# A change to a kernel

A Trainium2 kernel in raw Bass. Each change is traced through the code before it is run; then its result is given, and at the end why.

## The inputs

From the reference program:

~~~python
kernel_name = 'mk_flamingo_gated_d2_seqx_r8_1dc51c'
~~~

The reference program's inputs, by name, type and shape:

~~~text
x: float32 [4, 256, 128]
ctx_1024: float32 [4, 256, 128]
g_xattn: float32 [2]
g_ffn: float32 [2]
L0_xattn_Wq: float32 [128, 128]
L0_xattn_Wk: float32 [128, 128]
L0_xattn_Wv: float32 [128, 128]
L0_xattn_gru_wih: float32 [384, 128]
L0_xattn_gru_whh: float32 [384, 128]
L0_xattn_gru_bih: float32 [384]
L0_xattn_gru_bhh: float32 [384]
L0_xattn_slot_norm_w: float32 [128]
L0_xattn_input_norm_w: float32 [128]
L0_ffn_gate_w: float32 [8, 128]
L0_ffn_We: float32 [8, 128, 128]
L1_xattn_Wq: float32 [128, 64]
L1_xattn_bq: float32 [64]
L1_xattn_Wk: float32 [128, 64]
L1_xattn_bk: float32 [64]
L1_xattn_Wv: float32 [128, 64]
L1_xattn_bv: float32 [64]
L1_xattn_Wo: float32 [1024, 128]
L1_xattn_bo: float32 [128]
L1_ffn_W1: float32 [8, 128, 512]
L1_ffn_b1: float32 [8, 512]
L1_ffn_W2: float32 [8, 512, 128]
L1_ffn_b2: float32 [8, 128]
L1_ffn_Wr: float32 [128, 8]
L1_ffn_br: float32 [8]
~~~

## The kernel

This version passes the check below. Parts that the changes do not touch are left out, as marked.

~~~python
import concourse.bass as bass
from concourse import mybir
from contextlib import ExitStack
def flamingo_gated_two_layer_kernel(
    nc: bass.Bass,
    x_in: bass.AP, ctx_in: bass.AP, g_xattn: bass.AP, g_ffn: bass.AP,
    a0_Wq: bass.AP, a0_Wk: bass.AP, a0_Wv: bass.AP,
    gru_wih: bass.AP, gru_whh: bass.AP, gru_bih: bass.AP, gru_bhh: bass.AP,
    slot_norm_w: bass.AP, input_norm_w: bass.AP,
    f0_gate_w: bass.AP, f0_We: bass.AP,
    a1_Wq: bass.AP, a1_bq: bass.AP, a1_Wk: bass.AP, a1_bk: bass.AP,
    a1_Wv: bass.AP, a1_bv: bass.AP, a1_Wo: bass.AP, a1_bo: bass.AP,
    f1_W1: bass.AP, f1_b1: bass.AP, f1_W2: bass.AP, f1_b2: bass.AP,
    f1_Wr: bass.AP, f1_br: bass.AP,
    out: bass.AP,
):
    f32 = mybir.dt.float32
    f32r = mybir.dt.float32r
    u32 = mybir.dt.uint32
    ALU = mybir.AluOpType
    ACT = mybir.ActivationFunctionType
    AX_X = mybir.AxisListType.X
    B, S, D = x_in.shape
    T = B * S
    P = 128
    NT = T // P
    HT = NT // 2
    HW = HT * P
    BH = B // 2
    MT = S // P
    G3 = 3
    NE = f0_We.shape[0]
    DH = a1_Wq.shape[1]
    NHEAD = a1_Wo.shape[0] // DH
    HID = f1_W1.shape[2]
    NC = HID // P
    ITERS = 3
    SCALE = float(D) ** -0.5
    QSCALE = float(DH) ** -0.5
    RMS_EPS, LN_EPS = 1e-6, 1e-5
    R_BIH, R_BHH, R_SW, R_IW = 0, 3, 6, 7
    NROW_A = 8
    R_BQ, R_BK, R_BV, R_B1 = 0, 1, 2, 3
    R_B2 = R_B1 + NE * NC
    R_GW = R_B2 + NE
    NROW = R_GW + NE
# ... lines 47 to 52 left out
    with ctx:
        def sb(name, shape, dt=f32):
            return ctx.enter_context(nc.sbuf_tensor(name, shape, dt))
        def sem(name):
            return ctx.enter_context(nc.semaphore(name))
        ident = sb("ident", [P, P])
        neg_half = sb("neg_half", [P, NT])
        ones = sb("ones", [P, 1])
        iota8 = sb("iota8", [P, NE])
        rows_a = sb("rows_a", [NROW_A, P])
        vec_a = sb("vec_a", [P, NROW_A])
# ... lines 64 to 70 left out
        bq_s = sb("bq_s", [DH, 1])
# ... lines 72 to 76 left out
        pn_tok = sb("pn_tok", [P, NT, D])
        pnT = sb("pnT", [P, T])
        kqT = sb("kqT", [P, T])
        wq0 = sb("wq0", [P, D])
        wk0 = sb("wk0", [P, D])
        wv0 = sb("wv0", [P, D])
        wih = sb("wih", [P, G3, D])
        whh = sb("whh", [P, G3, D])
        mq = sb("mq", [P, D])
        wihT = sb("wihT", [P, G3 * D])
        whhT = sb("whhT", [P, G3 * D])
        gxw = sb("gxw", [P, G3 * D])
# ... lines 89 to 109 left out
        slots = sb("slots", [P, T])
        sq = sb("sq", [P, T])
        sn = sb("sn", [P, T])
        mse = sb("mse", [P, NT])
        rst = sb("rst", [P, NT])
        neg_max = sb("neg_max", [P, NT])
        row_sum = sb("row_sum", [P, NT])
        row_inv = sb("row_inv", [P, NT])
        E = sb("E", [P, NT, S])
        pv = sb("pv", [P, NT, D + 1])
        su = sb("su", [P, NT])
        siv = sb("siv", [P, NT])
        upd_tok = sb("upd_tok", [P, NT, D])
        updT = sb("updT", [P, T])
        tr = sb("tr", [P, T])
        tz = sb("tz", [P, T])
        rg = sb("rg", [P, T])
        t1 = sb("t1", [P, T])
        t2 = sb("t2", [P, T])
        nn = sb("nn", [P, T])
        dd = sb("dd", [P, T])
# ... lines 131 to 136 left out
        pT1 = [rg, dd]
# ... lines 138 to 165 left out
        NH = 4
# ... lines 167 to 170 left out
        PS = ctx.enter_context(nc.psum_tensor("PS", [P, 8, 512], f32))
        SC = PS[:, 0:4, :].rearrange("p (h b) c -> p h b c", h=2)
        R_, Z_, XN_, HN_ = 4, 5, 6, 7
        gates_dram = nc.dram_tensor("gates_dram", [NE, T], f32, kind="Internal").ap()
        ld_wv0 = sem("ld_wv0")
        ld_x, ld_c, ld_rows, ld_gate = sem("ld_x"), sem("ld_c"), sem("ld_rows"), sem("ld_gate")
        ld_qkv0, ld_gru, ld_a1, ld_f0 = sem("ld_qkv0"), sem("ld_gru"), sem("ld_a1"), sem("ld_f0")
# ... lines 178 to 181 left out
        vecA_ps, vecA_ready = sem("vecA_ps"), sem("vecA_ready")
# ... lines 183 to 185 left out
        mq_ps, mq_ready, wT_ps, wT_ready, gxw_ps, gxw_ready = (sem(n) for n in (
            "mq_ps", "mq_ready", "wT_ps", "wT_ready", "gxw_ps", "gxw_ready"))
        css_ready, cse_ready, crs_ready, pn_ready = sem("css_ready"), sem("cse_ready"), sem("crs_ready"), sem("pn_ready")
        pnT_ps, pnT_ready, kq_ps, kq_ready = sem("pnT_ps"), sem("pnT_ready"), sem("kq_ps"), sem("kq_ready")
# ... lines 190 to 198 left out
        slots_ready, sq_ready, ms_ps, mse_ready, rst_ready, rb_ps, sn_ready = (sem(n) for n in (
            "slots_ready", "sq_ready", "ms_ps", "mse_ready", "rst_ready", "rb_ps", "sn_ready"))
        score_ps, max_ready, exp_ready, pv_ready, upd_ps, upd_tok_ready, updT_ps, updT_ready = (sem(n) for n in (
            "score_ps", "max_ready", "exp_ready", "pv_ready", "upd_ps", "upd_tok_ready", "updT_ps", "updT_ready"))
        gr_ps, gn_ps, gz_ps, tr_ready, tz_ready, cand_in, cand_ready = (sem(n) for n in (
            "gr_ps", "gn_ps", "gz_ps", "tr_ready", "tz_ready", "cand_in", "cand_ready"))
        dve_step, dve_loop, res_ready = sem("dve_step"), sem("dve_loop"), sem("res_ready")
# ... lines 206 to 215 left out
        def cols(h):
            return slice(h * HW, (h + 1) * HW)
        def tiles(h):
            return slice(h * HT, (h + 1) * HT)
        def tiled(ap, n=HT):
            return ap.rearrange("p (t d) -> p t d", t=n)
        def row(v):
            return v.rearrange("(a d) -> a d", a=1)
# ... lines 224 to 281 left out
        def _(pool):
# ... lines 283 to 285 left out
            pool.memset(neg_half[:, :], -0.5).then_inc(consts, 1)
# ... lines 287 to 298 left out
            def slot_rstd(n, h):
                pool.wait_ge(mse_ready, n)
                pool.tensor_tensor(rst[:, tiles(h)], mse[:, tiles(h)], neg_half[:, 0:HT],
                                   ALU.pow).then_inc(rst_ready, 1)
# ... lines 303 to 307 left out
            pool.tensor_tensor(we0l[:, :, :], we0[:, :, :], we0h[:, :, :].bitcast(f32), ALU.subtract).then_inc(we0_ready, 1)
            pool.tensor_tensor(wrl[:, :], wr1[:, :], wrh[:, :].bitcast(f32), ALU.subtract).then_inc(we0_ready, 1)
            def slot_trip(it):
                slot_rstd(2 * it + 2, 1)
                slot_rstd(2 * it + 3, 0)
            slot_trip(0)
# ... lines 314 to 322 left out
            def token_rstd(k):
                for h in range(2):
                    pool.wait_ge(ln_var[k], h + 1)
                    pool.tensor_tensor(rs[:, k, tiles(h)], ve[:, k, tiles(h)], neg_half[:, 0:HT],
                                       ALU.pow).then_inc(ln_rstd[k], 1)
# ... lines 328 to 359 left out
        def _(act):
# ... lines 361 to 376 left out
            for h, bank in ((0, HN_), (1, R_)):
                act.wait_ge(kq_ps, h + 1)
                act.activation(kqT[:, cols(h)], PS[:, bank, :], ACT.Copy,
                               scale=vec_a[:, R_SW:R_SW + 1]).then_inc(kq_ready, 1)
            for n, (bank, dst) in enumerate(((XN_, whhT), (Z_, wihT))):
                act.wait_ge(wT_ps, n + 1)
                act.activation(dst[:, :], PS[:, bank, 0:G3 * D], ACT.Copy).then_inc(wT_ready, 1)
            def square_slots(n, h):
                act.wait_ge(slots_ready, n)
                act.activation(sq[:, cols(h)], slots[:, cols(h)], ACT.Square).then_inc(sq_ready, 1)
            def slot_exp(n, h):
                act.wait_ge(max_ready, n)
                for j in range(HT):
                    t = h * HT + j
                    last = act.activation(E[:, t, :], SC[:, h, j // MT, (j % MT) * S:(j % MT + 1) * S],
                                          ACT.Exp, bias=neg_max[:, t:t + 1], accum_out=row_sum[:, t:t + 1])
                last.then_inc(exp_ready, 1)
            def copy_updates(n, h):
                act.wait_ge(updT_ps, n)
                act.activation(updT[:, cols(h)], PS[:, XN_, :], ACT.Copy).then_inc(updT_ready, 1)
            def gates(n, h):
                act.wait_ge(gr_ps, n)
                act.activation(tr[:, cols(h)], PS[:, R_, :], ACT.Tanh, scale=0.5,
                               bias=b_gate[:, 0:1]).then_inc(tr_ready, 1)
                act.wait_ge(gz_ps, n)
                act.activation(tz[:, cols(h)], PS[:, Z_, :], ACT.Tanh, scale=0.5,
                               bias=b_gate[:, 1:2]).then_inc(tz_ready, 1)
                act.wait_ge(cand_in, n)
                act.activation(nn[:, cols(h)], t2[:, cols(h)], ACT.Tanh,
                               bias=vec_a[:, R_BIH + 2:R_BIH + 3]).then_inc(cand_ready, 1)
            act.wait_ge(bias_ready, 1)
            def slot_trip(it):
                square_slots(2 * it + 2, 1)
                slot_exp(2 * it + 1, 0)
                copy_updates(2 * it + 1, 0)
                slot_exp(2 * it + 2, 1)
                gates(2 * it + 1, 0)
                copy_updates(2 * it + 2, 1)
                square_slots(2 * it + 3, 0)
                gates(2 * it + 2, 1)
            slot_trip(0)
# ... lines 418 to 428 left out
            def norm_high(k, h):
                act.wait_ge(ln_back[k], h + 1)
                act.activation(xh[:, cols(h)], PS[:, 2 * h + 1, :], ACT.Copy).then_inc(xh_ready, 1)
            def keys1(h):
                act.wait_ge(kT1_ps, h + 1)
                act.activation(kT1[:, cols(h)], PS[0:DH, 6 + h, :], ACT.Identity,
                               bias=vec[0:DH, R_BK:R_BK + 1]).then_inc(kT1_ready, 1)
            def values1(n, h):
                act.wait_ge(vo1_ps, n)
                act.activation(vo1[:, tiles(h), :], tiled(PS[:, 4 + h, :]), ACT.Copy,
                               scale=tg[:, 1:2]).then_inc(vo1_ready, 1)
# ... lines 440 to 490 left out
        def _(dve):
            steps = [0]
            def link(ins):
                steps[0] += 1
                ins.then_inc(dve_step, 1)
                dve.wait_ge(dve_step, steps[0])
            def ln_stats(k, h):
                for j in range(HT):
                    last = dve.bn_stats(st[:, k, h * HT + j, :], x_tok[:, h * HT + j, :])
                link(last)
                for j in range(HT):
                    last = dve.bn_aggr(mv[:, k, h * HT + j, :], st[:, k, h * HT + j, :])
                link(last)
                dve.tensor_scalar_add(ve[:, k, tiles(h)], mv[:, k, tiles(h), 1], LN_EPS).then_inc(ln_var[k], 1)
            def ln_normalise(k, h):
                dve.wait_ge(ln_rstd[k], h + 1)
                for j in range(HT):
                    t = h * HT + j
                    last = dve.tensor_scalar(xn_tok[:, t, :], x_tok[:, t, :], mv[:, k, t, 0:1], rs[:, k, t:t + 1],
                                             ALU.subtract, ALU.mult)
                last.then_inc(ln_norm[k], 1)
            def norm_low(k, h, n):
                dve.wait_ge(xh_ready, n)
                dve.tensor_tensor(xl[:, cols(h)], PS[:, 2 * h + 1, :], xh[:, cols(h)].bitcast(f32),
                                  ALU.subtract).then_inc(xl_ready, 1)
# ... lines 516 to 534 left out
            dve.tensor_scalar_mul(b_gate[:, :], b_sum[:, :], 0.5).then_inc(bias_ready, 1)
            def slot_ms(n, h):
                dve.wait_ge(ms_ps, n)
                dve.tensor_scalar(mse[:, tiles(h)], SC[:, h, 0, 0:HT], 1.0 / D, RMS_EPS,
                                  ALU.mult, ALU.add).then_inc(mse_ready, 1)
            def slot_norm(n, h):
                dve.wait_ge(rb_ps, n)
                dve.tensor_tensor(sn[:, cols(h)], SC[:, h, 1, :], slots[:, cols(h)], ALU.mult).then_inc(sn_ready, 1)
            slot_ms(1, 0)
            slot_norm(1, 0)
            dve.wait_ge(gxw_ps, 1)
            dve.tensor_scalar(gxw[:, :], PS[:, R_, 0:G3 * D], vec_a[:, R_IW:R_IW + 1], None,
                              ALU.mult).then_inc(gxw_ready, 1)
            LOOP_STEPS = 2 * 7
            def slot_trip(it):
                k = [0]
                def loop_link(ins):
                    k[0] += 1
                    ins.then_inc(dve_loop, 1)
                    dve.wait_ge(dve_loop, LOOP_STEPS * it + k[0])
                def slot_max(n, h):
                    dve.wait_ge(score_ps, n)
                    dve.tensor_reduce(neg_max[:, tiles(h)], SC[:, h, :, :].rearrange("p b (m k) -> p (b m) k", m=MT),
                                      AX_X, ALU.max, negate=True).then_inc(max_ready, 1)
                def slot_values(n, h):
                    dve.wait_ge(exp_ready, n)
                    loop_link(dve.reciprocal(row_inv[:, tiles(h)], row_sum[:, tiles(h)]))
                    inv = row_inv[:, tiles(h)].rearrange("p (t a) -> p t a", a=1)
                    dve.tensor_copy(pv[:, tiles(h), D:D + 1], inv)
                    dve.tensor_tensor(pv[:, tiles(h), 0:D], pn_tok[:, tiles(h), :],
                                      inv.to_broadcast([P, HT, D]), ALU.mult).then_inc(pv_ready, 1)
                def scale_updates(n, h):
                    dve.wait_ge(upd_ps, n)
                    u = SC[:, h, :, 0:MT * (D + 1)].rearrange("p b (t c) -> p b t c", c=D + 1)
                    s_u = su[:, tiles(h)].rearrange("p (b t a) -> p b t a", b=BH, a=1)
                    loop_link(dve.tensor_scalar_add(s_u, u[:, :, :, D:D + 1], RMS_EPS))
                    loop_link(dve.reciprocal(siv[:, tiles(h)], su[:, tiles(h)]))
                    dve.tensor_tensor(upd_tok[:, tiles(h), :].rearrange("p (b t) d -> p b t d", b=BH),
                                      u[:, :, :, 0:D],
                                      siv[:, tiles(h)].rearrange("p (b t a) -> p b t a", b=BH, a=1)
                                      .to_broadcast([P, BH, MT, D]), ALU.mult).then_inc(upd_tok_ready, 1)
                def candidate(n, h):
                    c = cols(h)
                    dve.wait_ge(tr_ready, n)
                    loop_link(dve.tensor_scalar(rg[:, c], tr[:, c], 0.5, 0.5, ALU.mult, ALU.add))
                    dve.wait_ge(gn_ps, n)
                    loop_link(dve.scalar_tensor_tensor(t1[:, c], PS[:, HN_, :], vec_a[:, R_BHH + 2:R_BHH + 3],
                                                       rg[:, c], ALU.add, ALU.mult))
                    dve.tensor_tensor(t2[:, c], PS[:, XN_, :], t1[:, c], ALU.add).then_inc(cand_in, 1)
                def new_slots(n, h):
                    c = cols(h)
                    dve.wait_ge(cand_ready, n)
                    loop_link(dve.tensor_tensor(dd[:, c], slots[:, c], nn[:, c], ALU.subtract))
                    loop_link(dve.scalar_tensor_tensor(t1[:, c], tz[:, c], 1.0, dd[:, c], ALU.add, ALU.mult))
                    dve.scalar_tensor_tensor(slots[:, c], t1[:, c], 0.5, nn[:, c],
                                             ALU.mult, ALU.add).then_inc(slots_ready, 1)
                slot_max(2 * it + 1, 0)
                slot_values(2 * it + 1, 0)
                slot_ms(2 * it + 2, 1)
                scale_updates(2 * it + 1, 0)
                slot_norm(2 * it + 2, 1)
                slot_max(2 * it + 2, 1)
                slot_values(2 * it + 2, 1)
                candidate(2 * it + 1, 0)
                new_slots(2 * it + 1, 0)
                scale_updates(2 * it + 2, 1)
                slot_ms(2 * it + 3, 0)
                slot_norm(2 * it + 3, 0)
                candidate(2 * it + 2, 1)
                new_slots(2 * it + 2, 1)
                assert k[0] == LOOP_STEPS
            slot_trip(0)
# ... lines 607 to 628 left out
            def per_tile(ap, h):
                return ap[:, tiles(h)].rearrange("p (t a) -> p t a", a=1).to_broadcast([P, HT, NE])
# ... lines 631 to 714 left out
            def gate_output(n, s, h, first=False):
                y = PS[:, 4 + 2 * s + h, :]
                dst = acc if first else ygated
                dve.scalar_tensor_tensor(dst[:, cols(h)], y, b2s[s][:, 0:1], wbc[s][:, cols(h)],
                                         ALU.add, ALU.mult).then_inc(y1_gated, 1)
                if not first:
                    dve.wait_ge(y1_gated, 2 * n - 1 + h)
                    dve.tensor_tensor(acc[:, cols(h)], acc[:, cols(h)], ygated[:, cols(h)],
                                      ALU.add).then_inc(y1_added, 1)
# ... lines 724 to 747 left out
        def _(pe):
            def transposes(bank, src, h):
                for j in range(HT):
                    last = pe.transpose(bank[:, j * P:(j + 1) * P], src(h * HT + j), ident[:, :])
                return last
# ... lines 753 to 755 left out
            pe.wait_ge(ld_rows_a, 16 * len(row_loads_a))
            pe.transpose(PS[:, HN_, 0:NROW_A], rows_a[:, :], ident[0:NROW_A, 0:NROW_A]).then_inc(vecA_ps, 1)
            for h in range(2):
                pe.wait_ge(ln_norm[0], h + 1)
                transposes(PS[:, 2 * h, :], lambda t: xn_tok[:, t, :], h).then_inc(ln_back[0], 1)
            for h in range(2):
                pe.wait_ge(pn_ready, h + 1)
                transposes(PS[:, 2 * h + 1, :], lambda t: pn_tok[:, t, :], h).then_inc(pnT_ps, 1)
            def slot_ms(n, h):
                pe.wait_ge(sq_ready, n)
                for j in range(HT):
                    t = h * HT + j
                    last = pe.matmul(SC[:, h, 0, j:j + 1], sq[:, t * P:(t + 1) * P], ones[:, :], start=True, stop=True)
                last.then_inc(ms_ps, 1)
            def slot_rstd_rows(n, h):
                pe.wait_ge(rst_ready, n)
                for j in range(HT):
                    t = h * HT + j
                    last = pe.transpose(SC[:, h, 1, j * P:(j + 1) * P], rst[:, t:t + 1].to_broadcast([P, P]), ident[:, :])
                last.then_inc(rb_ps, 1)
            slot_ms(1, 0)
            pe.wait_ge(ld_gru, 32)
            for n, (bank, w) in enumerate(((XN_, whh), (Z_, wih))):
                for g in range(G3):
                    last = pe.transpose(PS[:, bank, g * D:(g + 1) * D], w[:, g, :], ident[:, :])
                last.then_inc(wT_ps, 1)
            pe.wait_ge(pnT_ready, 1)
            slot_rstd_rows(1, 0)
            pe.wait_ge(mq_ready, 1)
            pe.wait_ge(vecA_ready, 1)
            for h, bank in ((0, HN_), (1, R_)):
                pe.wait_ge(pnT_ready, h + 1)
                pe.matmul(PS[:, bank, :], mq[:, :], pnT[:, cols(h)], start=True, stop=True).then_inc(kq_ps, 1)
            pe.wait_ge(kq_ready, 2)
            pe.wait_ge(wT_ready, 2)
            pe.wait_ge(ld_wv0, 16)
            pe.matmul(PS[:, R_, 0:G3 * D], wv0[:, :], wihT[:, :], start=True, stop=True).then_inc(gxw_ps, 1)
            def slot_scores(n, h):
                pe.wait_ge(sn_ready, n)
                for j in range(HT):
                    t = h * HT + j
                    b = t // MT
                    last = pe.matmul(SC[:, h, j // MT, (j % MT) * S:(j % MT + 1) * S], kqT[:, t * P:(t + 1) * P],
                                     sn[:, b * S:(b + 1) * S], start=True, stop=True)
                last.then_inc(score_ps, 1)
            def slot_updates(n, h):
                pe.wait_ge(pv_ready, n)
                for b in range(BH):
                    for kt in range(MT):
                        for m in range(MT):
                            t = h * HT + b * MT + m
                            last = pe.matmul(SC[:, h, b, kt * (D + 1):(kt + 1) * (D + 1)],
                                             E[:, t, kt * P:(kt + 1) * P], pv[:, t, :],
                                             start=(m == 0), stop=(m == MT - 1))
                last.then_inc(upd_ps, 1)
            def updates_to_columns(n, h):
                pe.wait_ge(upd_tok_ready, n)
                pe.wait_ge(cand_in, n - 1)
                transposes(PS[:, XN_, :], lambda t: upd_tok[:, t, :], h).then_inc(updT_ps, 1)
            def state_gates(n, h, gates):
                c = cols(h)
                if R_ in gates:
                    pe.wait_ge(slots_ready, n)
                    pe.wait_ge(tr_ready, n - 1)
                    pe.matmul(PS[:, R_, :], whhT[:, 0:D], slots[:, c], start=True, stop=False)
                if Z_ in gates:
                    pe.wait_ge(tz_ready, n - 1)
                    pe.matmul(PS[:, Z_, :], whhT[:, D:2 * D], slots[:, c], start=True, stop=False)
                if HN_ in gates:
                    pe.wait_ge(cand_in, n - 1)
                    pe.matmul(PS[:, HN_, :], whhT[:, 2 * D:3 * D], slots[:, c], start=True, stop=True)
            def update_reset(n, h):
                pe.wait_ge(updT_ready, n)
                pe.matmul(PS[:, R_, :], gxw[:, 0:D], updT[:, cols(h)], start=False, stop=True).then_inc(gr_ps, 1)
            def update_rest(n, h):
                c = cols(h)
                pe.matmul(PS[:, XN_, :], gxw[:, 2 * D:3 * D], updT[:, c], start=True, stop=True).then_inc(gn_ps, 1)
                pe.matmul(PS[:, Z_, :], gxw[:, D:2 * D], updT[:, c], start=False, stop=True).then_inc(gz_ps, 1)
            def slot_trip(it):
                slot_scores(2 * it + 1, 0)
                if isinstance(it, int):
                    pe.wait_ge(gxw_ready, 1)
                state_gates(2 * it + 1, 0, (R_, Z_, HN_))
                slot_ms(2 * it + 2, 1)
                slot_updates(2 * it + 1, 0)
                slot_rstd_rows(2 * it + 2, 1)
                updates_to_columns(2 * it + 1, 0)
                slot_scores(2 * it + 2, 1)
                update_reset(2 * it + 1, 0)
                update_rest(2 * it + 1, 0)
                slot_updates(2 * it + 2, 1)
                state_gates(2 * it + 2, 1, (R_, Z_))
                updates_to_columns(2 * it + 2, 1)
                state_gates(2 * it + 2, 1, (HN_,))
                slot_ms(2 * it + 3, 0)
                update_reset(2 * it + 2, 1)
                slot_rstd_rows(2 * it + 3, 0)
                update_rest(2 * it + 2, 1)
            slot_trip(0)
# ... lines 855 to 872 left out
            def tokens_to_columns(k, h):
                pe.wait_ge(ln_norm[k], h + 1)
                transposes(PS[:, 2 * h + 1, :], lambda t: xn_tok[:, t, :], h).then_inc(ln_back[k], 1)
            def exact_product(bank, x_parts, w_parts):
                (xhi, xlo), (whi, wlo) = x_parts, w_parts
                pe.matmul(bank, xhi, whi, start=True, stop=False)
                pe.matmul(bank, xhi, wlo, start=False, stop=False)
                return pe.matmul(bank, xlo, whi, start=False, stop=True)
# ... lines 881 to 943 left out
            def router_logits():
                pe.wait_ge(xl_ready, 4)
                for t in range(NT):
                    c = slice(t * P, (t + 1) * P)
                    last = exact_product(PS[:, 4, t * NE:(t + 1) * NE], (xh[:, c], xl[:, c]), (wrh[:, :], wrl[:, :]))
                last.then_inc(lg1_ps, 1)
            def gate_columns():
                pe.wait_ge(gw1_ready, 1)
                for t in range(NT):
                    last = pe.transpose(PS[0:NE, 6 + t // HT, (t % HT) * P:(t % HT + 1) * P], gw1[:, t, :], ident[:, :])
                last.then_inc(gT1_ps, 1)
            def up(i, u):
                s, c = (u // NC) % 2, u % NC
                k = slice(c * P, (c + 1) * P)
                if c == 0:
                    pe.wait_ge(w1_ready, 2 * i + u // NC + 1)
                if not (isinstance(i, int) and 2 * NC * i + u < 2):
                    pe.wait_ge(hl_ready, 2 * NC * i + u - 1)
                for w, x, start, stop in ((w1h, xh, True, False), (w1h, xl, False, False), (w1l, xh, False, True)):
                    for h in range(2):
                        last = pe.matmul(PS[:, 2 * (u % 2) + h, :], w[s][:, k], x[:, cols(h)], start=start, stop=stop)
                last.then_inc(w1_ps, 1)
# ... lines 966 to 980 left out
            LAG = 2
            def expert_pair(i, last_pair):
                for u in range(2 * NC):
                    if u + LAG < 2 * NC or not last_pair:
                        up(i, u + LAG)
                    down(i, u)
# ... lines 987 to 999 left out
_INS = ["x", "ctx_1024", "g_xattn", "g_ffn", "L0_xattn_Wq", "L0_xattn_Wk", "L0_xattn_Wv",
# ... lines 1001 to 1005 left out
def kernel(**inputs):
# ... lines 1007 to 1012 left out
    for name in _INS:
        a = _np.ascontiguousarray(inputs[name])
        arrays[f"in_{name}"] = a
        args.append(nc.dram_tensor(f"in_{name}", a.shape, _mybir.dt.from_np(a.dtype), kind="ExternalInput").ap())
    shape = arrays["in_x"].shape
    args.append(nc.dram_tensor("out_x", shape, _mybir.dt.float32, kind="ExternalOutput").ap())
# ... lines 1019 to 1022 left out
~~~

## The check

Each version is built for the chip and then run in the instruction-level simulator with its race detector on. The run must end, and the outputs must be finite and agree with the reference within bounds. A version can fail by a data race, a semaphore race, a deadlock, NaN or inf, wrong values, a read of memory that it has not written, or a refusal by the build. The simulator fills memory that was never written with NaN and refuses most reads of bytes that still belong to an earlier tile. The race detector takes semaphore waits and drains, with what follows from them, as order. Queue order serves between TensorE's matmuls and transposes, except in the row-tile case below; on another engine it does not order a compute instruction's write after an earlier compute instruction's read, whatever the distance. It also counts as data races, when nothing orders them, two engines on one PSUM bank and 32-partition quadrant, reads included; two matmuls from different row tiles of one tiling mode into one bank and quadrant; and two Pool instructions in which different Q7 cores both read or both write the same 16 partitions, the cores being counted from each operand's start partition. A wait on an engine's compute instruction covers its earlier compute instructions. Most reads of SBUF or PSUM bytes last written under another tensor's name are refused, padding included.

## Change 1, to the kernel above

~~~diff
--- before.py
+++ after.py
@@ -58,6 +58,7 @@
         ident = sb("ident", [P, P])
         neg_half = sb("neg_half", [P, NT])
         ones = sb("ones", [P, 1])
+        inv_d = sb("inv_d", [P, 1])
         iota8 = sb("iota8", [P, NE])
         rows_a = sb("rows_a", [NROW_A, P])
         vec_a = sb("vec_a", [P, NROW_A])
@@ -68,6 +69,7 @@
         br_bc = sb("br_bc", [P, NE])
         b_gate = sb("b_gate", [P, 2])
         b_sum = sb("b_sum", [P, 2])
+        b_hn = sb("b_hn", [P, 1])
         bq_s = sb("bq_s", [DH, 1])
         bo_bc = sb("bo_bc", [P, D])
         bias_row = sb("bias_row", [P, D])
@@ -123,18 +125,19 @@
         updT = sb("updT", [P, T])
         tr = sb("tr", [P, T])
         tz = sb("tz", [P, T])
-        rg = sb("rg", [P, T])
+        hn = sb("hn", [P, T])
+        zg = sb("zg", [P, T])
+        zs = sb("zs", [P, T])
         t1 = sb("t1", [P, T])
         t2 = sb("t2", [P, T])
         nn = sb("nn", [P, T])
-        dd = sb("dd", [P, T])
         xn_tok = sb("xn_tok", [P, NT, D])
         xnT = sn
         ctxT = pnT
         kT1 = nn[0:DH, :]
         qT1 = sq[0:DH, :]
         vo1 = updT[:, :].rearrange("p (t d) -> p t d", t=NT)
-        pT1 = [rg, dd]
+        pT1 = [hn, zg]
         acc = t1
         odd_acc = sb("odd_acc", [P, NT, D])
         lg = sb("lg", [P, NT, NE])
@@ -202,7 +205,9 @@
             "score_ps", "max_ready", "exp_ready", "pv_ready", "upd_ps", "upd_tok_ready", "updT_ps", "updT_ready"))
         gr_ps, gn_ps, gz_ps, tr_ready, tz_ready, cand_in, cand_ready = (sem(n) for n in (
             "gr_ps", "gn_ps", "gz_ps", "tr_ready", "tz_ready", "cand_in", "cand_ready"))
-        dve_step, dve_loop, res_ready = sem("dve_step"), sem("dve_loop"), sem("res_ready")
+        ghn_ps, cand_state = sem("ghn_ps"), sem("cand_state")
+        hn_ready, zg_ready, zs_ready = sem("hn_ready"), sem("zg_ready"), sem("zs_ready")
+        dve_step, dve_loop = sem("dve_step"), sem("dve_loop")
         lg0_ps, dl_ready, ed_ready, gw0_ready, y0_ps, y0_read, y0_sum = (sem(n) for n in (
             "lg0_ps", "dl_ready", "ed_ready", "gw0_ready", "y0_ps", "y0_read", "y0_sum"))
         q1_ps, q1_ready, s1_ps, max1_ready, exp1_ready, p1_ready, pT1_ps, pT1_ready, o1_ps = (sem(n) for n in (
@@ -283,6 +288,7 @@
             pool.memset(rows[:, :], 0.0).then_inc(rows_clear, 1)
             pool.memset(ident[:, :], 0.0).then_inc(id_clear, 1)
             pool.memset(ones[:, :], 1.0)
+            pool.memset(inv_d[:, :], 1.0 / D)
             pool.memset(neg_half[:, :], -0.5).then_inc(consts, 1)
             pool.wait_ge(id_clear, 1)
             pool.affine_select(out=ident[:, :], in_=ident[:, :], compare_op=ALU.not_equal, fill=1.0,
@@ -307,10 +313,16 @@
             pool.wait_ge(we0_high, 2)
             pool.tensor_tensor(we0l[:, :, :], we0[:, :, :], we0h[:, :, :].bitcast(f32), ALU.subtract).then_inc(we0_ready, 1)
             pool.tensor_tensor(wrl[:, :], wr1[:, :], wrh[:, :].bitcast(f32), ALU.subtract).then_inc(we0_ready, 1)
-            def slot_trip(it):
+            def keep_slots(n, h):
+                pool.wait_ge(zg_ready, n)
+                pool.tensor_tensor(zs[:, cols(h)], zg[:, cols(h)], slots[:, cols(h)], ALU.mult).then_inc(zs_ready, 1)
+            def slot_trip(it, first=False):
+                if not first:
+                    slot_rstd(2 * it + 1, 0)
                 slot_rstd(2 * it + 2, 1)
-                slot_rstd(2 * it + 3, 0)
-            slot_trip(0)
+                keep_slots(2 * it + 1, 0)
+                keep_slots(2 * it + 2, 1)
+            slot_trip(0, True)
             pool.wait_ge(ld_a1, 64)
             n, k = NHEAD, 0
             while n > 1:
@@ -378,43 +390,69 @@
                 act.wait_ge(kq_ps, h + 1)
                 act.activation(kqT[:, cols(h)], PS[:, bank, :], ACT.Copy,
                                scale=vec_a[:, R_SW:R_SW + 1]).then_inc(kq_ready, 1)
-            for n, (bank, dst) in enumerate(((XN_, whhT), (Z_, wihT))):
+            for n, (bank, dst) in enumerate(((Z_, wihT), (XN_, whhT))):
                 act.wait_ge(wT_ps, n + 1)
                 act.activation(dst[:, :], PS[:, bank, 0:G3 * D], ACT.Copy).then_inc(wT_ready, 1)
             def square_slots(n, h):
                 act.wait_ge(slots_ready, n)
                 act.activation(sq[:, cols(h)], slots[:, cols(h)], ACT.Square).then_inc(sq_ready, 1)
-            def slot_exp(n, h):
-                act.wait_ge(max_ready, n)
-                for j in range(HT):
-                    t = h * HT + j
-                    last = act.activation(E[:, t, :], SC[:, h, j // MT, (j % MT) * S:(j % MT + 1) * S],
+            def slot_exp(n, h, b):
+                act.wait_ge(max_ready, 2 * n - 1 + b)
+                for m in range(MT):
+                    t = h * HT + b * MT + m
+                    last = act.activation(E[:, t, :], SC[:, h, b, m * S:(m + 1) * S],
                                           ACT.Exp, bias=neg_max[:, t:t + 1], accum_out=row_sum[:, t:t + 1])
                 last.then_inc(exp_ready, 1)
-            def copy_updates(n, h):
-                act.wait_ge(updT_ps, n)
-                act.activation(updT[:, cols(h)], PS[:, XN_, :], ACT.Copy).then_inc(updT_ready, 1)
-            def gates(n, h):
+            def state_candidate(n, h):
+                act.wait_ge(ghn_ps, n)
+                act.activation(hn[:, cols(h)], PS[:, HN_, :], ACT.Identity, scale=0.5,
+                               bias=b_hn[:, 0:1]).then_inc(hn_ready, 1)
+            def copy_updates(n, h, b):
+                c = slice(h * HW + b * S, h * HW + (b + 1) * S)
+                act.wait_ge(updT_ps, 2 * n - 1 + b)
+                act.activation(updT[:, c], SC[:, h, b, 0:S], ACT.Copy).then_inc(updT_ready, 1)
+            def reset_gate(n, h):
                 act.wait_ge(gr_ps, n)
                 act.activation(tr[:, cols(h)], PS[:, R_, :], ACT.Tanh, scale=0.5,
                                bias=b_gate[:, 0:1]).then_inc(tr_ready, 1)
+            def update_gate(n, h):
                 act.wait_ge(gz_ps, n)
                 act.activation(tz[:, cols(h)], PS[:, Z_, :], ACT.Tanh, scale=0.5,
                                bias=b_gate[:, 1:2]).then_inc(tz_ready, 1)
+                act.wait_ge(tz_ready, n)
+                act.activation(zg[:, cols(h)], tz[:, cols(h)], ACT.Copy, scale=0.5, bias=0.5).then_inc(zg_ready, 1)
+            def candidate_tanh(n, h):
                 act.wait_ge(cand_in, n)
                 act.activation(nn[:, cols(h)], t2[:, cols(h)], ACT.Tanh,
                                bias=vec_a[:, R_BIH + 2:R_BIH + 3]).then_inc(cand_ready, 1)
             act.wait_ge(bias_ready, 1)
-            def slot_trip(it):
-                square_slots(2 * it + 2, 1)
-                slot_exp(2 * it + 1, 0)
-                copy_updates(2 * it + 1, 0)
-                slot_exp(2 * it + 2, 1)
-                gates(2 * it + 1, 0)
-                copy_updates(2 * it + 2, 1)
-                square_slots(2 * it + 3, 0)
-                gates(2 * it + 2, 1)
-            slot_trip(0)
+            def slot_trip(it, first=False):
+                a, b = 2 * it + 1, 2 * it + 2
+                if not first:
+                    square_slots(a, 0)
+                    state_candidate(a, 0)
+                square_slots(b, 1)
+                slot_exp(a, 0, 0)
+                slot_exp(a, 0, 1)
+                if first:
+                    act.wait_ge(gxw_ps, 1)
+                    act.activation(gxw[:, :], PS[:, XN_, 0:G3 * D], ACT.Copy,
+                                   scale=vec_a[:, R_IW:R_IW + 1]).then_inc(gxw_ready, 1)
+                    state_candidate(a, 0)
+                state_candidate(b, 1)
+                copy_updates(a, 0, 0)
+                slot_exp(b, 1, 0)
+                copy_updates(a, 0, 1)
+                slot_exp(b, 1, 1)
+                reset_gate(a, 0)
+                update_gate(a, 0)
+                copy_updates(b, 1, 0)
+                candidate_tanh(a, 0)
+                copy_updates(b, 1, 1)
+                reset_gate(b, 1)
+                update_gate(b, 1)
+                candidate_tanh(b, 1)
+            slot_trip(0, True)
             with act.Fori(1, ITERS) as it:
                 slot_trip(it)
             act.wait_ge(ld_gate, 32)
@@ -532,78 +570,89 @@
                                   crs[:, tiles(h)].rearrange("p (t a) -> p t a", a=1).to_broadcast([P, HT, D]),
                                   ALU.mult).then_inc(pn_ready, 1)
             link(dve.tensor_tensor(b_sum[:, :], vec_a[:, R_BIH:R_BIH + 2], vec_a[:, R_BHH:R_BHH + 2], ALU.add))
+            dve.tensor_scalar_mul(b_hn[:, :], vec_a[:, R_BHH + 2:R_BHH + 3], 0.5)
             dve.tensor_scalar_mul(b_gate[:, :], b_sum[:, :], 0.5).then_inc(bias_ready, 1)
             def slot_ms(n, h):
                 dve.wait_ge(ms_ps, n)
-                dve.tensor_scalar(mse[:, tiles(h)], SC[:, h, 0, 0:HT], 1.0 / D, RMS_EPS,
-                                  ALU.mult, ALU.add).then_inc(mse_ready, 1)
+                dve.tensor_scalar_add(mse[:, tiles(h)], SC[:, h, 0, 0:HT], RMS_EPS).then_inc(mse_ready, 1)
             def slot_norm(n, h):
                 dve.wait_ge(rb_ps, n)
                 dve.tensor_tensor(sn[:, cols(h)], SC[:, h, 1, :], slots[:, cols(h)], ALU.mult).then_inc(sn_ready, 1)
             slot_ms(1, 0)
             slot_norm(1, 0)
-            dve.wait_ge(gxw_ps, 1)
-            dve.tensor_scalar(gxw[:, :], PS[:, R_, 0:G3 * D], vec_a[:, R_IW:R_IW + 1], None,
-                              ALU.mult).then_inc(gxw_ready, 1)
             LOOP_STEPS = 2 * 7
-            def slot_trip(it):
+            def slot_trip(it, first=False):
                 k = [0]
                 def loop_link(ins):
                     k[0] += 1
                     ins.then_inc(dve_loop, 1)
                     dve.wait_ge(dve_loop, LOOP_STEPS * it + k[0])
-                def slot_max(n, h):
-                    dve.wait_ge(score_ps, n)
-                    dve.tensor_reduce(neg_max[:, tiles(h)], SC[:, h, :, :].rearrange("p b (m k) -> p (b m) k", m=MT),
+                def batch(h, b):
+                    return slice(h * HT + b * MT, h * HT + (b + 1) * MT)
+                def slot_max(n, h, b):
+                    dve.wait_ge(score_ps, 2 * n - 1 + b)
+                    dve.tensor_reduce(neg_max[:, batch(h, b)], SC[:, h, b, :].rearrange("p (m k) -> p m k", m=MT),
                                       AX_X, ALU.max, negate=True).then_inc(max_ready, 1)
-                def slot_values(n, h):
-                    dve.wait_ge(exp_ready, n)
-                    loop_link(dve.reciprocal(row_inv[:, tiles(h)], row_sum[:, tiles(h)]))
-                    inv = row_inv[:, tiles(h)].rearrange("p (t a) -> p t a", a=1)
-                    dve.tensor_copy(pv[:, tiles(h), D:D + 1], inv)
-                    dve.tensor_tensor(pv[:, tiles(h), 0:D], pn_tok[:, tiles(h), :],
-                                      inv.to_broadcast([P, HT, D]), ALU.mult).then_inc(pv_ready, 1)
-                def scale_updates(n, h):
-                    dve.wait_ge(upd_ps, n)
-                    u = SC[:, h, :, 0:MT * (D + 1)].rearrange("p b (t c) -> p b t c", c=D + 1)
-                    s_u = su[:, tiles(h)].rearrange("p (b t a) -> p b t a", b=BH, a=1)
-                    loop_link(dve.tensor_scalar_add(s_u, u[:, :, :, D:D + 1], RMS_EPS))
-                    loop_link(dve.reciprocal(siv[:, tiles(h)], su[:, tiles(h)]))
-                    dve.tensor_tensor(upd_tok[:, tiles(h), :].rearrange("p (b t) d -> p b t d", b=BH),
-                                      u[:, :, :, 0:D],
-                                      siv[:, tiles(h)].rearrange("p (b t a) -> p b t a", b=BH, a=1)
-                                      .to_broadcast([P, BH, MT, D]), ALU.mult).then_inc(upd_tok_ready, 1)
+                def slot_values(n, h, b):
+                    t = batch(h, b)
+                    dve.wait_ge(exp_ready, 2 * n - 1 + b)
+                    loop_link(dve.reciprocal(row_inv[:, t], row_sum[:, t]))
+                    inv = row_inv[:, t].rearrange("p (t a) -> p t a", a=1)
+                    dve.tensor_copy(pv[:, t, D:D + 1], inv)
+                    dve.tensor_tensor(pv[:, t, 0:D], pn_tok[:, t, :], inv.to_broadcast([P, MT, D]),
+                                      ALU.mult).then_inc(pv_ready, 1)
+                def scale_updates(n, h, b):
+                    t = batch(h, b)
+                    dve.wait_ge(upd_ps, 2 * n - 1 + b)
+                    u = SC[:, h, b, 0:MT * (D + 1)].rearrange("p (t c) -> p t c", c=D + 1)
+                    loop_link(dve.tensor_scalar_add(su[:, t].rearrange("p (t a) -> p t a", a=1), u[:, :, D:D + 1], RMS_EPS))
+                    loop_link(dve.reciprocal(siv[:, t], su[:, t]))
+                    dve.tensor_tensor(upd_tok[:, t, :], u[:, :, 0:D],
+                                      siv[:, t].rearrange("p (t a) -> p t a", a=1).to_broadcast([P, MT, D]),
+                                      ALU.mult).then_inc(upd_tok_ready, 1)
+                def candidate_state(n, h):
+                    c = cols(h)
+                    dve.wait_ge(tr_ready, n)
+                    dve.wait_ge(hn_ready, n)
+                    ins = dve.scalar_tensor_tensor(t1[:, c], tr[:, c], 1.0, hn[:, c], ALU.add, ALU.mult)
+                    ins.then_inc(cand_state, 1)
                 def candidate(n, h):
                     c = cols(h)
-                    dve.wait_ge(tr_ready, n)
-                    loop_link(dve.tensor_scalar(rg[:, c], tr[:, c], 0.5, 0.5, ALU.mult, ALU.add))
                     dve.wait_ge(gn_ps, n)
-                    loop_link(dve.scalar_tensor_tensor(t1[:, c], PS[:, HN_, :], vec_a[:, R_BHH + 2:R_BHH + 3],
-                                                       rg[:, c], ALU.add, ALU.mult))
+                    dve.wait_ge(cand_state, n)
                     dve.tensor_tensor(t2[:, c], PS[:, XN_, :], t1[:, c], ALU.add).then_inc(cand_in, 1)
                 def new_slots(n, h):
                     c = cols(h)
                     dve.wait_ge(cand_ready, n)
-                    loop_link(dve.tensor_tensor(dd[:, c], slots[:, c], nn[:, c], ALU.subtract))
-                    loop_link(dve.scalar_tensor_tensor(t1[:, c], tz[:, c], 1.0, dd[:, c], ALU.add, ALU.mult))
-                    dve.scalar_tensor_tensor(slots[:, c], t1[:, c], 0.5, nn[:, c],
-                                             ALU.mult, ALU.add).then_inc(slots_ready, 1)
-                slot_max(2 * it + 1, 0)
-                slot_values(2 * it + 1, 0)
-                slot_ms(2 * it + 2, 1)
-                scale_updates(2 * it + 1, 0)
-                slot_norm(2 * it + 2, 1)
-                slot_max(2 * it + 2, 1)
-                slot_values(2 * it + 2, 1)
-                candidate(2 * it + 1, 0)
-                new_slots(2 * it + 1, 0)
-                scale_updates(2 * it + 2, 1)
-                slot_ms(2 * it + 3, 0)
-                slot_norm(2 * it + 3, 0)
-                candidate(2 * it + 2, 1)
-                new_slots(2 * it + 2, 1)
+                    dve.wait_ge(zs_ready, n)
+                    loop_link(dve.scalar_tensor_tensor(t1[:, c], zg[:, c], 1.0, nn[:, c], ALU.subtract, ALU.mult))
+                    dve.tensor_tensor(slots[:, c], zs[:, c], t1[:, c], ALU.subtract).then_inc(slots_ready, 1)
+                a, b = 2 * it + 1, 2 * it + 2
+                if not first:
+                    slot_ms(a, 0)
+                    slot_norm(a, 0)
+                slot_max(a, 0, 0)
+                slot_max(a, 0, 1)
+                slot_values(a, 0, 0)
+                slot_ms(b, 1)
+                slot_values(a, 0, 1)
+                slot_norm(b, 1)
+                scale_updates(a, 0, 0)
+                scale_updates(a, 0, 1)
+                slot_max(b, 1, 0)
+                slot_max(b, 1, 1)
+                slot_values(b, 1, 0)
+                slot_values(b, 1, 1)
+                candidate_state(a, 0)
+                scale_updates(b, 1, 0)
+                scale_updates(b, 1, 1)
+                candidate(a, 0)
+                new_slots(a, 0)
+                candidate_state(b, 1)
+                candidate(b, 1)
+                new_slots(b, 1)
                 assert k[0] == LOOP_STEPS
-            slot_trip(0)
+            slot_trip(0, True)
             with dve.Fori(1, ITERS) as it:
                 slot_trip(it)
             dve.wait_ge(tg_ready, 1)
@@ -755,17 +804,25 @@
             pe.matmul(PS[:, R_, 0:D], wk0[:, :], wq0[:, :], start=True, stop=True).then_inc(mq_ps, 1)
             pe.wait_ge(ld_rows_a, 16 * len(row_loads_a))
             pe.transpose(PS[:, HN_, 0:NROW_A], rows_a[:, :], ident[0:NROW_A, 0:NROW_A]).then_inc(vecA_ps, 1)
-            for h in range(2):
+            def slots_to_columns(h):
                 pe.wait_ge(ln_norm[0], h + 1)
                 transposes(PS[:, 2 * h, :], lambda t: xn_tok[:, t, :], h).then_inc(ln_back[0], 1)
-            for h in range(2):
+            def context_to_columns(h):
                 pe.wait_ge(pn_ready, h + 1)
                 transposes(PS[:, 2 * h + 1, :], lambda t: pn_tok[:, t, :], h).then_inc(pnT_ps, 1)
+            def slot_keys(h, bank):
+                pe.wait_ge(mq_ready, 1)
+                pe.wait_ge(pnT_ready, h + 1)
+                pe.matmul(PS[:, bank, :], mq[:, :], pnT[:, cols(h)], start=True, stop=True).then_inc(kq_ps, 1)
+            def gru_transposes(bank, w):
+                for g in range(G3):
+                    last = pe.transpose(PS[:, bank, g * D:(g + 1) * D], w[:, g, :], ident[:, :])
+                last.then_inc(wT_ps, 1)
             def slot_ms(n, h):
                 pe.wait_ge(sq_ready, n)
                 for j in range(HT):
                     t = h * HT + j
-                    last = pe.matmul(SC[:, h, 0, j:j + 1], sq[:, t * P:(t + 1) * P], ones[:, :], start=True, stop=True)
+                    last = pe.matmul(SC[:, h, 0, j:j + 1], sq[:, t * P:(t + 1) * P], inv_d[:, :], start=True, stop=True)
                 last.then_inc(ms_ps, 1)
             def slot_rstd_rows(n, h):
                 pe.wait_ge(rst_ready, n)
@@ -773,85 +830,106 @@
                     t = h * HT + j
                     last = pe.transpose(SC[:, h, 1, j * P:(j + 1) * P], rst[:, t:t + 1].to_broadcast([P, P]), ident[:, :])
                 last.then_inc(rb_ps, 1)
+            pe.wait_ge(vecA_ready, 1)
+            slots_to_columns(0)
+            slots_to_columns(1)
+            context_to_columns(0)
             slot_ms(1, 0)
-            pe.wait_ge(ld_gru, 32)
-            for n, (bank, w) in enumerate(((XN_, whh), (Z_, wih))):
-                for g in range(G3):
-                    last = pe.transpose(PS[:, bank, g * D:(g + 1) * D], w[:, g, :], ident[:, :])
-                last.then_inc(wT_ps, 1)
+            slot_keys(0, HN_)
+            context_to_columns(1)
             pe.wait_ge(pnT_ready, 1)
             slot_rstd_rows(1, 0)
-            pe.wait_ge(mq_ready, 1)
-            pe.wait_ge(vecA_ready, 1)
-            for h, bank in ((0, HN_), (1, R_)):
-                pe.wait_ge(pnT_ready, h + 1)
-                pe.matmul(PS[:, bank, :], mq[:, :], pnT[:, cols(h)], start=True, stop=True).then_inc(kq_ps, 1)
-            pe.wait_ge(kq_ready, 2)
-            pe.wait_ge(wT_ready, 2)
-            pe.wait_ge(ld_wv0, 16)
-            pe.matmul(PS[:, R_, 0:G3 * D], wv0[:, :], wihT[:, :], start=True, stop=True).then_inc(gxw_ps, 1)
-            def slot_scores(n, h):
+            slot_keys(1, R_)
+            pe.wait_ge(ld_gru, 32)
+            gru_transposes(Z_, wih)
+            gru_transposes(XN_, whh)
+            def slot_scores(n, h, b):
                 pe.wait_ge(sn_ready, n)
-                for j in range(HT):
-                    t = h * HT + j
-                    b = t // MT
-                    last = pe.matmul(SC[:, h, j // MT, (j % MT) * S:(j % MT + 1) * S], kqT[:, t * P:(t + 1) * P],
-                                     sn[:, b * S:(b + 1) * S], start=True, stop=True)
+                for m in range(MT):
+                    t = h * HT + b * MT + m
+                    last = pe.matmul(SC[:, h, b, m * S:(m + 1) * S], kqT[:, t * P:(t + 1) * P],
+                                     sn[:, h * HW + b * S:h * HW + (b + 1) * S], start=True, stop=True)
                 last.then_inc(score_ps, 1)
-            def slot_updates(n, h):
-                pe.wait_ge(pv_ready, n)
-                for b in range(BH):
-                    for kt in range(MT):
-                        for m in range(MT):
-                            t = h * HT + b * MT + m
-                            last = pe.matmul(SC[:, h, b, kt * (D + 1):(kt + 1) * (D + 1)],
-                                             E[:, t, kt * P:(kt + 1) * P], pv[:, t, :],
-                                             start=(m == 0), stop=(m == MT - 1))
+            def slot_updates(n, h, b):
+                pe.wait_ge(pv_ready, 2 * n - 1 + b)
+                for kt in range(MT):
+                    for m in range(MT):
+                        t = h * HT + b * MT + m
+                        last = pe.matmul(SC[:, h, b, kt * (D + 1):(kt + 1) * (D + 1)],
+                                         E[:, t, kt * P:(kt + 1) * P], pv[:, t, :],
+                                         start=(m == 0), stop=(m == MT - 1))
                 last.then_inc(upd_ps, 1)
-            def updates_to_columns(n, h):
-                pe.wait_ge(upd_tok_ready, n)
-                pe.wait_ge(cand_in, n - 1)
-                transposes(PS[:, XN_, :], lambda t: upd_tok[:, t, :], h).then_inc(updT_ps, 1)
-            def state_gates(n, h, gates):
-                c = cols(h)
-                if R_ in gates:
-                    pe.wait_ge(slots_ready, n)
+            def updates_to_columns(n, h, b):
+                pe.wait_ge(upd_tok_ready, 2 * n - 1 + b)
+                for m in range(MT):
+                    last = pe.transpose(SC[:, h, b, m * P:(m + 1) * P], upd_tok[:, h * HT + b * MT + m, :], ident[:, :])
+                last.then_inc(updT_ps, 1)
+            def state_reset(n, h):
+                pe.wait_ge(slots_ready, n)
+                if not (isinstance(n, int) and n == 1):
                     pe.wait_ge(tr_ready, n - 1)
-                    pe.matmul(PS[:, R_, :], whhT[:, 0:D], slots[:, c], start=True, stop=False)
-                if Z_ in gates:
+                pe.matmul(PS[:, R_, :], whhT[:, 0:D], slots[:, cols(h)], start=True, stop=False)
+            def state_update(n, h):
+                pe.wait_ge(slots_ready, n)
+                if not (isinstance(n, int) and n == 1):
                     pe.wait_ge(tz_ready, n - 1)
-                    pe.matmul(PS[:, Z_, :], whhT[:, D:2 * D], slots[:, c], start=True, stop=False)
-                if HN_ in gates:
+                pe.matmul(PS[:, Z_, :], whhT[:, D:2 * D], slots[:, cols(h)], start=True, stop=False)
+            def state_candidate(n, h):
+                pe.wait_ge(slots_ready, n)
+                if not (isinstance(n, int) and n == 1):
+                    pe.wait_ge(hn_ready, n - 1)
+                pe.matmul(PS[:, HN_, :], whhT[:, 2 * D:3 * D], slots[:, cols(h)], start=True, stop=True).then_inc(ghn_ps, 1)
+            def update_reset(n, h):
+                pe.wait_ge(updT_ready, 2 * n)
+                pe.matmul(PS[:, R_, :], gxw[:, 0:D], updT[:, cols(h)], start=False, stop=True).then_inc(gr_ps, 1)
+            def update_update(n, h):
+                pe.matmul(PS[:, Z_, :], gxw[:, D:2 * D], updT[:, cols(h)], start=False, stop=True).then_inc(gz_ps, 1)
+            def update_candidate(n, h):
+                if not (isinstance(n, int) and n == 1):
                     pe.wait_ge(cand_in, n - 1)
-                    pe.matmul(PS[:, HN_, :], whhT[:, 2 * D:3 * D], slots[:, c], start=True, stop=True)
-            def update_reset(n, h):
-                pe.wait_ge(updT_ready, n)
-                pe.matmul(PS[:, R_, :], gxw[:, 0:D], updT[:, cols(h)], start=False, stop=True).then_inc(gr_ps, 1)
-            def update_rest(n, h):
-                c = cols(h)
-                pe.matmul(PS[:, XN_, :], gxw[:, 2 * D:3 * D], updT[:, c], start=True, stop=True).then_inc(gn_ps, 1)
-                pe.matmul(PS[:, Z_, :], gxw[:, D:2 * D], updT[:, c], start=False, stop=True).then_inc(gz_ps, 1)
-            def slot_trip(it):
-                slot_scores(2 * it + 1, 0)
-                if isinstance(it, int):
+                pe.matmul(PS[:, XN_, :], gxw[:, 2 * D:3 * D], updT[:, cols(h)], start=True, stop=True).then_inc(gn_ps, 1)
+            def slot_trip(it, first=False):
+                a, b = 2 * it + 1, 2 * it + 2
+                if not first:
+                    slot_ms(a, 0)
+                    state_candidate(a, 0)
+                    state_update(a, 0)
+                    slot_rstd_rows(a, 0)
+                    state_reset(a, 0)
+                slot_scores(a, 0, 0)
+                slot_scores(a, 0, 1)
+                slot_ms(b, 1)
+                if first:
+                    pe.wait_ge(kq_ready, 2)
+                    pe.wait_ge(wT_ready, 2)
+                    pe.wait_ge(ld_wv0, 16)
+                    pe.matmul(PS[:, XN_, 0:G3 * D], wv0[:, :], wihT[:, :], start=True, stop=True).then_inc(gxw_ps, 1)
+                    state_candidate(a, 0)
+                    state_update(a, 0)
+                    state_reset(a, 0)
+                slot_rstd_rows(b, 1)
+                state_candidate(b, 1)
+                slot_updates(a, 0, 0)
+                slot_updates(a, 0, 1)
+                slot_scores(b, 1, 0)
+                updates_to_columns(a, 0, 0)
+                slot_scores(b, 1, 1)
+                updates_to_columns(a, 0, 1)
+                if first:
                     pe.wait_ge(gxw_ready, 1)
-                state_gates(2 * it + 1, 0, (R_, Z_, HN_))
-                slot_ms(2 * it + 2, 1)
-                slot_updates(2 * it + 1, 0)
-                slot_rstd_rows(2 * it + 2, 1)
-                updates_to_columns(2 * it + 1, 0)
-                slot_scores(2 * it + 2, 1)
-                update_reset(2 * it + 1, 0)
-                update_rest(2 * it + 1, 0)
-                slot_updates(2 * it + 2, 1)
-                state_gates(2 * it + 2, 1, (R_, Z_))
-                updates_to_columns(2 * it + 2, 1)
-                state_gates(2 * it + 2, 1, (HN_,))
-                slot_ms(2 * it + 3, 0)
-                update_reset(2 * it + 2, 1)
-                slot_rstd_rows(2 * it + 3, 0)
-                update_rest(2 * it + 2, 1)
-            slot_trip(0)
+                update_reset(a, 0)
+                slot_updates(b, 1, 0)
+                update_update(a, 0)
+                slot_updates(b, 1, 1)
+                update_candidate(a, 0)
+                updates_to_columns(b, 1, 0)
+                state_reset(b, 1)
+                updates_to_columns(b, 1, 1)
+                state_update(b, 1)
+                update_reset(b, 1)
+                update_update(b, 1)
+                update_candidate(b, 1)
+            slot_trip(0, True)
             with pe.Fori(1, ITERS) as it:
                 slot_trip(it)
             for h in range(2):
~~~

### Trace

1. The hunks in order.
   - Buffers: adds `inv_d`, `b_hn`, `hn`, `zg`, `zs`. Drops `rg`, `dd`. `pT1` becomes `[hn, zg]`.
   - Semaphores: adds `ghn_ps`, `cand_state`, `hn_ready`, `zg_ready`, `zs_ready`. Drops `res_ready`.
   - Pool: memset of `inv_d`, new `keep_slots`, a reordered `slot_trip`.
   - ACT: wT copies swap order, exponentials and update copies go per batch, `hn`, `zg` and `gxw` are now written here.
   - DVE: `b_hn`, a mean without the 1/D multiply, per-batch max, values and scale, a new candidate split, no `gxw` step.
   - PE prologue: transposes, `slot_ms`, `slot_keys` and the GRU transposes are reordered. The waits on `kq_ready`, `wT_ready` and `ld_wv0` move.
   - PE trip: per-batch scores, updates and transposes in banks 0-3. `gxw` goes to bank XN_.

2. Shapes. `HW` is one 512-column bank, so HT = 4 and T = 1024. SC has two banks per half, so BH = 2, S = 256, MT = 2. Half 0 holds banks 0 and 1, half 1 holds banks 2 and 3. R_, Z_, XN_, HN_ are 4 to 7. The added SBUF growth is two more [P, T] buffers minus one plus small columns, about 4 KiB per partition; the total cannot be formed from the printed lines.

3. `inv_d`: written before `pool.memset(neg_half...).then_inc(consts, 1)`, as `ones` was. It is a [P, 1] fp32 moving operand and PE reads it in `slot_ms`. The product is the mean, and DVE then adds RMS_EPS, so the value is the old one. `b_hn` is written before the `b_gate` instruction whose `bias_ready` ACT awaits, and that wait covers the earlier instruction.

4. Per-batch counts. `score_ps` is incremented in the order (a,0),(a,1),(b,0),(b,1). With it = 0 and waits `2 * n - 1 + b`, the thresholds are 1, 2 for n = 1 and 3, 4 for n = 2. At it = 1 they are 5, 6, 7, 8, at it = 2 they are 9 to 12. `max_ready`, `exp_ready`, `pv_ready`, `upd_ps`, `upd_tok_ready`, `updT_ps` and `updT_ready` run in the same order. `update_reset` waits `2 * n`, both batches. DVE links: per half, values 2, scales 4, new_slots 1, hence 7, and 14 per trip. The assert holds.

5. Gate algebra. With tr = tanh(x/2), `(tr + 1) * hn` and hn = 0.5(HN + b) equals sigmoid times (HN + b). zg = 0.5 tz + 0.5 is z. slots becomes zs - (z - 1)·nn = z·slots + (1 - z)·nn, as before. ACT reads `tz` after its own `act.wait_ge(tz_ready, n)`. DVE reads `zs` after `zs_ready`.

6. Banks in the first trip. Is bank XN_ free for the `gxw` matmul? `pe.wait_ge(wT_ready, 2)` covers ACT's whhT copy. HN_ and R_ are released by `kq_ready` 2 just above, and Z_ by `wT_ready`. The overwrite of XN_ by `update_candidate(1, 0)` comes after `pe.wait_ge(gxw_ready, 1)`. No conflict there.

7. Does the new ACT order stall? `state_candidate(b,1)` on PE waits `hn_ready` 1. ACT gives it after the two exponentials of a and the gxw copy. Those need `score_ps`, `max_ready` and `gxw_ps`, all from PE work issued before that wait. Closed. `state_reset(b,1)` waits `tr_ready` 1, which follows `update_reset(a,0)`, issued earlier.

8. The moved prologue waits. The old text had, before any score:
   `pe.wait_ge(kq_ready, 2)`, then `wT_ready`, `ld_wv0`, gxw, and only then `slot_trip(0)`.
   The new prologue ends at `gru_transposes(XN_, whh)`. In `slot_trip(0, True)`, `not first` is false, so the first calls are `slot_scores(1, 0, 0)` and `slot_scores(1, 0, 1)`, then `slot_ms(2, 1)`. Only after that stands `if first: pe.wait_ge(kq_ready, 2)`.
   The scores read `kqT[:, t * P:(t + 1) * P]` for t = 0..3 as stationary operand. The writer is ACT: `act.activation(kqT[:, cols(h)], PS[:, bank, :], ...).then_inc(kq_ready, 1)`.

9. Does something else order that write before the read? The only wait in `slot_scores` is `pe.wait_ge(sn_ready, n)` with n = 1. Its chain runs back: `sn_ready` from DVE after `rb_ps` 1, from PE `slot_rstd_rows(1, 0)` after `rst_ready` 1, from Pool after `mse_ready` 1, from DVE after `ms_ps` 1, from PE after `sq_ready` 1. The matmul behind `ms_ps` 1 is issued before `slot_keys(0, HN_)`, so the first square belongs before the ACT copy of kqT. The chain therefore carries ACT's progress only to a point ahead of the kqT write.

10. Remaining PE waits between `slot_keys` and the scores: `mq_ready`, `pnT_ready` 1 and 2, `rst_ready`, `ld_gru`. The matmul that fills HN_ needs `pnT_ready` before it runs, and ACT's kqT copy waits `kq_ps`, which that matmul gives. None of these waits can follow the copy. `gru_transposes` has no wait. ACT's later signals, `wT_ready` and `sq_ready` 2, are awaited only after both score groups. PE queue order orders PE against PE and says nothing of an ACT write. So the `kqT` cols(0) write and the read by `slot_scores(1, 0, ·)` stand unordered.

11. Could timing hide it? The copy probably lands before the DVE norm finishes, so values may be right. Between engines the race detector takes order only from waits and drains, with what follows from them. Lines 516-534 of DVE are not printed. A wait there on `kq_ready` would close the gap, but nothing DVE does in the shown code reads kqT.

12. Other hidden places: ACT lines 361-376 hold the initial copies and the square. PE now has `slot_ms(1, 0)` before `context_to_columns(1)`, and `vecA_ready` is awaited first. If ACT copied both pnT halves before squaring, PE and ACT would wait on each other. The lines are not shown, so this stays a possibility only.

13. Loop reuse: `t1` is rewritten in `new_slots` after `cand_ready`, itself after `cand_in`. In later trips `hn` and `zg` are rewritten after `ghn_ps` and `gz_ps`, which follow `slots_ready`. Bank 0 and 1 reuse at a new trip follows `updT_ready`. These hold.

14. Weighing. The unordered pair on `kqT` in the first trip rests on printed lines and does not depend on the schedule. A prologue deadlock is possible only through unseen lines. The forecast is a data race between ACT's kqT copy and PE's first score matmuls.

Verdict before the run: it fails with a data race (chance of passing: 7 in 100).

### Result

The version failed with a data race.

~~~text
RaceCondition: Single-core race (core 0)
READ(kqT) without proper synchronization with prior op WRITE(kqT) which is Activation instruction #14, but this READ is only synchronized with Activation instructions through #13.
Prior Instruction I-338 : ACT Activation wait:S[kq_ps]>=1 out=[dt.float32@kqT_set:[[1024, 128], [1, 512]]] in=[dt.float32@PS_set+3584:[[4096, 128], [1, 512]], 0, dt.float32@vec_a_set+6:[[8, 128], [1, 1]], 0] func=ActivationFunctionType.Copy  update:S[kq_ready]++1
Current Instruction I-1408 :  PE Matmult wait:S[sn_ready]>=1 out=[dt.float32@PS_set:[[4096, 128], [1, 256]]] in=[dt.float32@sn_set:[[1024, 128], [1, 256]], dt.float32@kqT_set:[[1024, 128], [1, 128]]] start_tensor_calc=True stop_tensor_calc=True tile_size=(128, 128) tile_position=(0, 0) 
~~~

## Trying a fix

Steps 8 to 10 of the trace found this fault. I-338 is ACT's cols(0) copy, ACT instruction #14, updating `kq_ready`; I-1408 is the first score matmul, ordered only through #13 by `sn_ready` 1. A wait on `kq_ready` 1 must precede the scores.

~~~diff
--- before.py
+++ after.py
@@ -897,4 +897,6 @@
                     slot_rstd_rows(a, 0)
                     state_reset(a, 0)
+                if first:
+                    pe.wait_ge(kq_ready, 1)
                 slot_scores(a, 0, 0)
                 slot_scores(a, 0, 1)
~~~

Count 1 is given by the cols(0) copy, whose `kq_ps` 1 comes from a matmul issued before the scores, so no cycle arises. The later wait for 2 still covers half 1 and the banks HN_ and R_. No semaphore or space is added, and ACT increments both counts in order. The main risk is a second fault in the rewritten trips or in left-out code after them, which the early stop may have hidden. Chance of passing: 84 in 100.

The patched version passed the check.

The pass confirms that the added wait orders the half 0 scores in the simulator; the patched version was not run on a chip. It cures the fault with no more order than needed: count 1 is the awaited copy, in the first trip only. One reading goes too far: "ordered only through #13 by `sn_ready` 1"; the message prints the read's own wait on `sn_ready` but does not say which wait reaches #13.

## Why change 1 failed

The check decides it: between engines its race detector takes order only from semaphore waits and drains, so a read on another engine needs a wait that covers the write. Before the change, the prologue's wait for both copies stood ahead of every score.

The Trainium skill's overview says the engines run in parallel and are ordered only by semaphores, so a chip could load `kqT` before ACT has written it. Timing may hide that; the failing version was not run on a chip.

The trace in hindsight. Steps 8 to 10 decided it, but step 10's list of PE waits between `slot_keys` and the scores, "`mq_ready`, `pnT_ready` 1 and 2, `rst_ready`, `ld_gru`", is false: `context_to_columns(1)` also waits `pn_ready` >= 2 there. That is a DVE signal and did not cover the copy. Step 7 also has a slip: `max_ready` comes from DVE, not "all from PE work", though the PE scores it needs are issued earlier.

Step 12's possible prologue deadlock rested on left-out lines. The patched version keeps this prologue and passes, so it has no such deadlock in the simulator. Step 11's doubt about unseen DVE lines is settled by the message: no wait covers #14. Step 2 inferred its shapes; the printed row stride of 1024 agrees with T. Its buffer count is misstated: three [P, T] buffers (`hn`, `zg`, `zs`) are added and two (`rg`, `dd`) dropped, though the net of one, about 4 KiB per partition, is right.

To carry over. When a wait moves later in an engine's program, list every call now ahead of it and check each operand's writer, and each earlier reader of what the call overwrites, against the waits still in front; a chain through another signal from the same engine covers that engine only up to the instruction which gave it.
